# A change to a kernel

A Trainium2 kernel in Tile for eight cores. Each change is traced through the code before it is run; then its result is given, and at the end why.

## The inputs

From the reference program:

~~~python
kernel_name = 'mk_xattn_ffn_d2_seqx_r4_b1f57e'
~~~

The reference program's inputs, by name, type and shape, before any split over the cores:

~~~text
x: bfloat16 [16, 128, 256]
ctx_1024: bfloat16 [16, 128, 256]
L0_xattn_Wq: bfloat16 [256, 256]
L0_xattn_Wkv: bfloat16 [256, 512]
L0_xattn_Wout: bfloat16 [256, 256]
L0_ffn_clip_x: bfloat16 [1]
L0_ffn_clip_down: bfloat16 [1]
L0_ffn_w_gate: bfloat16 [704, 256]
L0_ffn_w_up: bfloat16 [704, 256]
L0_ffn_w_down: bfloat16 [256, 704]
L1_xattn_igate_kernel: bfloat16 [768, 4]
L1_xattn_igate_bias: bfloat16 [4]
L1_xattn_fgate_kernel: bfloat16 [768, 4]
L1_xattn_fgate_bias: bfloat16 [4]
L1_xattn_rms_scale: bfloat16 [64]
L1_ffn_gate_w: bfloat16 [256, 8]
L1_ffn_w1: bfloat16 [8, 256, 1024]
L1_ffn_w3: bfloat16 [8, 256, 1024]
L1_ffn_w2: bfloat16 [8, 1024, 256]
~~~

## The kernel

This version passes the check below. Parts that the changes do not touch are left out, as marked.

~~~python
from contextlib import ExitStack
from concourse import bass, mybir
import concourse.tile as tile
from concourse.dve_ops import TENSOR_MUL_SAT
F32 = mybir.dt.float32
BF = mybir.dt.bfloat16
F16 = mybir.dt.float16
I32 = mybir.dt.int32
U32 = mybir.dt.uint32
ACT = mybir.ActivationFunctionType
ALU = mybir.AluOpType
AX = mybir.AxisListType
P = 128
RG = [list(range(8))]
R16 = 1536.0
def input_shard_spec():
    b = (("core_a", "core_b", "hbm"), None, None)
    return {"x": b, "ctx_1024": b}
def kernel(tc, ins, outs):
    nc = tc.nc
    with ExitStack() as st:
        _body(tc, nc, ins, outs, st)
def _body(tc, nc, ins, outs, st):
    V, S, G, T, SY = nc.vector, nc.scalar, nc.gpsimd, nc.tensor, nc.sync
    big = st.enter_context(tc.sbuf_pool(name="big", bufs=1))
    kp = st.enter_context(tc.sbuf_pool(name="kp", bufs=1))
    sm = st.enter_context(tc.sbuf_pool(name="sm", bufs=1))
    front = ExitStack()
    con = front.enter_context(tc.sbuf_pool(name="con", bufs=1))
    wk = front.enter_context(tc.sbuf_pool(name="wk", bufs=2))
    x_d, c_d = ins["x"], ins["ctx_1024"]
    out = outs[0]
    S.preload_act_table_set("natural_log_exp_and_others")
    x = con.tile([P, 2, 256], BF, name="x")
    SY.dma_start(out=x[:], in_=x_d.rearrange("b p d -> p b d"))
    cx = con.tile([P, 2, 256], BF, name="cx")
    S.dma_start(out=cx[:], in_=c_d.rearrange("b p d -> p b d"))
    wkv = con.tile([P, 2, 512], BF, name="wkv")
    SY.dma_start(out=wkv[:], in_=ins["L0_xattn_Wkv"].rearrange("(k p) n -> p k n", p=P))
    wq = con.tile([P, 2, 256], BF, name="wq")
    SY.dma_start(out=wq[:], in_=ins["L0_xattn_Wq"].rearrange("(k p) n -> p k n", p=P))
    wnat = []
    for i, nm in enumerate(("L0_ffn_w_gate", "L0_ffn_w_up")):
        t = con.tile([P, 6, 256], BF, name=f"wn{i}")
        d = ins[nm]
        SY.dma_start(out=t[:, 0:5, :], in_=d[0:640, :].rearrange("(c p) h -> p c h", p=P))
        SY.dma_start(out=t[0:64, 5, :], in_=d[640:704, :])
        wnat.append(t)
    wdn = con.tile([P, 2, 704], BF, name="wdn")
    SY.dma_start(out=wdn[:], in_=ins["L0_ffn_w_down"].rearrange("(k p) n -> p k n", p=P))
    wo = con.tile([P, 2, 256], BF, name="wo")
    SY.dma_start(out=wo[:], in_=ins["L0_xattn_Wout"].rearrange("(k p) n -> p k n", p=P))
    clip = con.tile([P, 2], BF, name="clip")
    SY.dma_start(out=clip[:, 0:1], in_=ins["L0_ffn_clip_x"][:].unsqueeze(0).to_broadcast([P, 1]))
    SY.dma_start(out=clip[:, 1:2], in_=ins["L0_ffn_clip_down"][:].unsqueeze(0).to_broadcast([P, 1]))
    gk = con.tile([P, 2, 6, 4], BF, name="gk")
    SY.dma_start(out=gk[:, 0], in_=ins["L1_xattn_igate_kernel"].rearrange("(k p) h -> p k h", p=P))
    SY.dma_start(out=gk[:, 1], in_=ins["L1_xattn_fgate_kernel"].rearrange("(k p) h -> p k h", p=P))
    gb = con.tile([8, 2], BF, name="gb")
    for i, nm in enumerate(("L1_xattn_igate_bias", "L1_xattn_fgate_bias")):
        for b in range(2):
            SY.dma_start(out=gb[4 * b : 4 * b + 4, i : i + 1], in_=ins[nm][:].unsqueeze(1))
    rms = con.tile([P, 64], BF, name="rms")
    SY.dma_start(out=rms[:], in_=ins["L1_xattn_rms_scale"][:].unsqueeze(0).to_broadcast([P, 64]))
    gw = con.tile([P, 2, 8], BF, name="gw")
    SY.dma_start(out=gw[:], in_=ins["L1_ffn_gate_w"].rearrange("(k p) e -> p k e", p=P))
    moe_w = []
    for e in range(8):
        moe_w.append((
            big.tile([P, 2, 1024], BF, name=f"w1_{e}"),
            big.tile([P, 2, 1024], BF, name=f"w3_{e}"),
            big.tile([P, 8, 256], BF, name=f"w2_{e}"),
        ))
    moe_q = []
    for e in range(8):
        moe_q.append((moe_w[e][0], ins["L1_ffn_w1"][e].rearrange("(k p) f -> p k f", p=P)))
        moe_q.append((moe_w[e][1], ins["L1_ffn_w3"][e].rearrange("(k p) f -> p k f", p=P)))
        moe_q.append((moe_w[e][2], ins["L1_ffn_w2"][e].rearrange("(c p) d -> p c d", p=P)))
    last = [None]
    def moe_load(n, after=None):
        for _ in range(min(n, len(moe_q))):
            t, src = moe_q.pop(0)
            d = SY.dma_start(out=t[:], in_=src)
            if after is not None:
                tc.add_manual_dep(d.ins, after.ins.name, mybir.DependencyInfo(mybir.DependencyClass.Sync, mybir.DependencyReason.DATA), reason="pace")
                after = None
            elif last[0] is not None:
                tc.add_manual_dep(d.ins, last[0].ins.name, mybir.DependencyInfo(mybir.DependencyClass.NoSync, mybir.DependencyReason.DATA), reason="order")
            last[0] = d
    moe_load(4)
    zer = kp.tile([P, 512], BF, name="zer")
    V.memset(zer[:], 0.0)
    idb = kp.tile([P, P], BF, name="idb")
    G.memset(idb[:], 0.0)
    G.affine_select(out=idb[:], in_=idb[:], pattern=[[-1, P]], compare_op=ALU.not_equal, fill=1.0, base=0, channel_multiplier=1)
    idh = con.tile([P, P], F16, name="idh")
    G.tensor_copy(idh[:], idb[:])
    evn = con.tile([P, 2], F32, name="evn")
    G.memset(evn[:], 1.0)
    for q in range(4):
        r = slice(32 * q, 32 * q + 32)
        G.affine_select(out=evn[r, 0:1], in_=evn[r, 0:1], pattern=[[0, 1]], compare_op=ALU.is_ge, fill=0.0, base=15, channel_multiplier=-1)
        G.affine_select(out=evn[r, 1:2], in_=evn[r, 1:2], pattern=[[0, 1]], compare_op=ALU.is_ge, fill=0.0, base=-16, channel_multiplier=1)
    oh32 = con.tile([P, 8], BF, name="oh32")
# ... lines 105 to 107 left out
        G.affine_select(out=oh32[r], in_=oh32[r], pattern=[[1, 8]], compare_op=ALU.not_equal, fill=1.0, base=0, channel_multiplier=-1)
    vau = con.tile([P, 2, 16, 17], F16, name="vau")
    G.memset(vau[:, :, :, 16:17], 1.0)
    mneg = []
    for q in range(4):
        t = con.tile([P, 2, 32], BF, name=f"mneg{q}")
        G.memset(t[:], 0.0)
        mneg.append(t)
    ones = con.tile([P, P], BF, name="ones")
    V.memset(ones[:], 1.0)
    onef = con.tile([P, P], F32, name="onef")
    V.memset(onef[:], 1.0)
    noh = con.tile([40, 8], BF, name="noh")
    G.tensor_scalar(out=noh[:], in0=oh32[0:40], scalar1=-1.0, scalar2=None, op0=ALU.mult)
    M2 = con.tile([40, P], BF, name="M2")
    G.memset(M2[:], 0.0)
    A2 = con.tile([40, P], BF, name="A2")
    G.memset(A2[:], 0.0)
    tri = con.tile([P, P], BF, name="tri")
    G.affine_select(out=tri[:], in_=ones[:], pattern=[[1, P]], compare_op=ALU.is_gt, fill=0.0, base=0, channel_multiplier=-1)
    neg = con.tile([P, 4, P], BF, name="neg")
    G.affine_select(out=neg[:], in_=zer[:].rearrange("p (a b) -> p a b", a=4), pattern=[[0, 4], [1, P]], compare_op=ALU.is_ge, fill=-1e30, base=0, channel_multiplier=-1)
    ioti = con.tile([P, 256], I32, name="ioti")
    G.iota(ioti[:], pattern=[[1, 256]], base=0, channel_multiplier=0)
    iob = kp.tile([P, 256], BF, name="iob")
    G.tensor_copy(iob[:], ioti[:])
    io8 = con.tile([P, 8], F32, name="io8")
    G.tensor_copy(io8[:], ioti[:, 0:8])
    idf = con.tile([P, P], F32, name="idf")
    G.tensor_copy(idf[:], idb[:])
    hTs = [kp.tile([P, 8, 256], BF, name=f"hT{q}") for q in range(2)]
    wm = []
    for i in range(2):
        t = sm.tile([P, 6], F32, name=f"wmx{i}")
        G.memset(t[64:128, 5:6], 1.0)
        wm.append(t)
    ln_t = {}
    def ln_stats(xin, b, tag):
        if tag not in ln_t:
            ln_t[tag] = (sm.tile([P, 2, 6], F32, name=f"st6{tag}"), sm.tile([P, 2, 2], F32, name=f"mv{tag}"), sm.tile([P, 2, 1], F32, name=f"lv{tag}"), sm.tile([P, 2, 1], F32, name=f"rs{tag}"))
        st6, mv, lv, rs = ln_t[tag]
        V.bn_stats(st6[:, b], xin(b))
        V.bn_aggr(mv[:, b], st6[:, b])
    def ln_eps(bs, tag):
        st6, mv, lv, rs = ln_t[tag]
        V.tensor_scalar(out=lv[:, bs], in0=mv[:, bs, 1:2], scalar1=1e-5, scalar2=None, op0=ALU.add)
    def ln_rstd(bs, tag):
        st6, mv, lv, rs = ln_t[tag]
        S.activation(lv[:, bs], lv[:, bs], ACT.Ln)
        S.activation(rs[:, bs], lv[:, bs], ACT.Exp, scale=-0.5)
    def ln_apply(xin, dst, b, tag):
        st6, mv, lv, rs = ln_t[tag]
        V.tensor_scalar(out=dst[:, b], in0=xin(b), scalar1=mv[:, b, 0:1], scalar2=rs[:, b], op0=ALU.subtract, op1=ALU.mult)
    wT, sws, ivs, q16s = [], [], [], []
    for i in range(2):
        wT.append(con.tile([P, 2, 704], BF, name=f"wT{i}"))
        sws.append(sm.tile([P, 6], F32, name=f"sw{i}"))
        ivs.append(sm.tile([P, 6], F32, name=f"iv{i}"))
        q16s.append(con.tile([P, 6, 256], F16, name=f"q16{i}", tag=f"q16{i}"))
    dmx = sm.tile([P, 2], F32, name="dmx")
    dsc = sm.tile([P, 2], F32, name="dsc")
    div = sm.tile([P, 2], F32, name="div")
    d16 = con.tile([P, 2, 704], F16, name="d16", tag="d16")
    wdT = con.tile([P, 6, 256], BF, name="wdT")
    def w_reduce(i, part):
        lo, hi, n_p = ((0, 2, P), (2, 4, P), (4, 5, P), (5, 6, 64))[part]
        V.tensor_reduce(out=wm[i][:n_p, lo:hi], in_=wnat[i][:n_p, lo:hi], axis=AX.X, op=ALU.max, apply_absolute_value=True)
    def w_scale(i):
        V.tensor_scalar(out=sws[i][:], in0=wm[i][:], scalar1=1.0 / 127.0, scalar2=None, op0=ALU.mult)
        V.reciprocal(ivs[i][:], sws[i][:])
        for c in range(6):
            n_p = P if c < 5 else 64
            G.tensor_scalar(out=q16s[i][:n_p, c], in0=wnat[i][:n_p, c], scalar1=ivs[i][:n_p, c : c + 1], scalar2=R16, op0=ALU.mult, op1=ALU.add)
    def w_int(i):
        V.tensor_scalar(out=wnat[i][:, 0:5], in0=q16s[i][:, 0:5], scalar1=R16, scalar2=127.0, op0=ALU.subtract, op1=ALU.min)
        V.tensor_scalar(out=wnat[i][0:64, 5], in0=q16s[i][0:64, 5], scalar1=R16, scalar2=127.0, op0=ALU.subtract, op1=ALU.min)
    def d_reduce(k):
        V.tensor_reduce(out=dmx[:, k : k + 1], in_=wdn[:, k], axis=AX.X, op=ALU.max, apply_absolute_value=True)
    def d_scale():
        V.tensor_scalar(out=dsc[:], in0=dmx[:], scalar1=1.0 / 127.0, scalar2=None, op0=ALU.mult)
        V.reciprocal(div[:], dsc[:])
        for k in range(2):
            G.tensor_scalar(out=d16[:, k], in0=wdn[:, k], scalar1=div[:, k : k + 1], scalar2=R16, op0=ALU.mult, op1=ALU.add)
    def d_int():
        for k in range(2):
            V.tensor_scalar(out=wdn[:, k], in0=d16[:, k], scalar1=R16, scalar2=dsc[:, k : k + 1], op0=ALU.subtract, op1=ALU.mult)
    EN = mybir.EngineType
    cur = [None]
    def small(shape, dt, name):
        return cur[0].tile(shape, dt, name=name, tag="sml", bufs=2)
    def one(shape, dt, name):
        return cur[0].tile(shape, dt, name=name, tag="one", bufs=5)
    dum = [None]
    def warm(n):
        for _ in range(n):
            T.matmul(dum[0][:], lhsT=zer[:, 0:P], rhs=zer[:], start=True, stop=True)
    def act_copy(o, i):
        S.activation(o, i, ACT.Identity)
    def transposed(src, idt, dt, name, engines, by="k", alloc=one, out_dt=None):
        dst = [con.tile([P, 2, P], out_dt or dt, name=f"{name}{h}") for h in range(2)]
        for h in range(2):
            pt = alloc([P, 2, P], dt, f"p{name}{h}")
            for g in range(2):
                k, b = (h, g) if by == "k" else (g, h)
                T.transpose(pt[:, g], src[:, b, k * P : k * P + P], idt[:])
            engines[h](dst[h][:], pt[:])
        return dst
    def flat(t):
        return t[:].rearrange("p b n -> p (b n)")
    def w_transpose(i, k):
        pt = one([P, 704], BF, "ptw")
        for c in range(6):
            n_p = P if c < 5 else 64
            T.transpose(pt[:, c * P : c * P + n_p], wnat[i][:n_p, c, k * P : k * P + P], idb[:n_p, :n_p])
        S.activation(wT[i][:, k], pt[:], ACT.Identity)
    def d_transpose(g):
        pt = one([P, 3, 256], BF, "ptd")
        for c3 in range(3):
            c = 3 * g + c3
            n_p = P if c < 5 else 64
            for k in range(2):
                T.transpose(pt[:n_p, c3, k * P : k * P + P], wdn[:, k, c * P : c * P + n_p], idb[:])
        if g == 0:
            S.activation(wdT[:, 0:3], pt[:], ACT.Identity)
        else:
            S.activation(wdT[:, 3:5], pt[:, 0:2], ACT.Identity)
            S.activation(wdT[0:64, 5], pt[0:64, 2], ACT.Identity)
    psA = ExitStack()
    cur[0] = psA.enter_context(tc.psum_pool(name="psA", bufs=1))
    dum[0] = cur[0].tile([P, 512], F32, name="dumA")
    with tc.manual_schedule(engines={EN.PE, EN.DVE, EN.Activation}):
        warm(5)
        xb = lambda b: x[:, b]
        xn = con.tile([P, 2, 256], F16, name="xn")
# ... lines 242 to 247 left out
        kT = [con.tile([P, 2, 256], F16, name=f"kT{par}") for par in range(2)]
# ... lines 249 to 262 left out
        qT = [con.tile([P, 256], F16, name=f"qT{t}") for t in range(2)]
# ... lines 264 to 268 left out
        def v_proj(b):
            pv = small([P, 256], F32, "pv")
            for k in range(2):
                T.matmul(pv[:], lhsT=cxT[k][:, b], rhs=wkv[:, k, 256:512], start=(k == 0), stop=(k == 1))
            S.activation(vau[:, b, :, 0:16], pv[:].rearrange("p (h d) -> p h d", d=16), ACT.Identity)
        x1 = [con.tile([P, 256], F32, name=f"x1{b}") for b in range(2)]
        x1b = lambda b: x1[b][:]
        po_t = [None, None]
        def s_unit(b, g):
            bs = slice(b * P, b * P + P)
            r = slice(32 * g, 32 * g + 32)
            ps_s = one([P, 4, P], F32, "ps_s")
            for c in range(4):
                t, par = c // 2, c % 2
                T.matmul(ps_s[:, c], lhsT=qT[t][r, bs], rhs=kT[par][r, t, bs], start=True, stop=True)
            V.tensor_reduce(out=mneg[2 * b + g // 2][:, g % 2, 0:4], in_=ps_s[:], axis=AX.X, op=ALU.max, negate=True)
        def m_unit(b, u, cp):
            pm = small([P, P], BF, "pm")
            r2 = slice(64 * u, 64 * u + 64)
            T.transpose(pm[r2, :], mneg[2 * b + u][:].rearrange("p a c -> p (a c)"), idb[:])
            mT = wk.tile([P, P], BF, name="mT")
            cp(mT[r2, :], pm[r2, :])
            return mT
        def e_unit(b, g, mT):
# ... lines 293 to 300 left out
            at = wk.tile([P, 4, P], F16, name="at", bufs=4)
            def go():
                S.activation(at[:], ps_t[:], ACT.Exp, scale=0.25)
            return at, go
        def av_unit(b, g, at):
            if g == 0:
                po_t[b] = small([P, 16, 17], F32, "po")
            for c in range(4):
                h = 8 * (c // 2) + 2 * g + c % 2
                T.matmul(po_t[b][:, h], lhsT=at[:, c], rhs=vau[:, b, h], start=True, stop=True)
        def o_norm(b):
            po = po_t[b]
            rc = sm.tile([P, 16, 1], F32, name=f"rc{b}")
            V.reciprocal(rc[:], po[:, :, 16:17])
            ob = wk.tile([P, 16, 16], F16, name="ob")
            V.tensor_tensor(out=ob[:], in0=po[:, :, 0:16], in1=rc[:].to_broadcast([P, 16, 16]), op=ALU.mult)
            return ob
        def o_T(b, ob, cp):
            pt = small([P, 2, P], F16, "pto")
            oT = con.tile([P, 2, P], F16, name=f"oT{b}")
            for k in range(2):
                T.transpose(pt[:, k], ob[:].rearrange("p h d -> p (h d)")[:, k * P : k * P + P], idh[:])
            cp(oT[:], pt[:])
            return oT
        def o_proj(b, oT):
            pw = small([P, 256], F32, "pw")
            for k in range(2):
                T.matmul(pw[:], lhsT=oT[:, k], rhs=wo[:, k], start=(k == 0), stop=(k == 1))
            V.tensor_tensor(out=x1[b][:], in0=x[:, b], in1=pw[:], op=ALU.add)
        h0 = con.tile([P, 2, 256], F32, name="h0")
        ext = sm.tile([P, 2, 2], F32, name="ext")
        def extremes(b):
            V.tensor_reduce(out=ext[:, b, 0:1], in_=x1[b][:], axis=AX.X, op=ALU.max)
            V.tensor_reduce(out=ext[:, b, 1:2], in_=x1[b][:], axis=AX.X, op=ALU.min)
        sg = sm.tile([P, 2], F32, name="sg")
        sgr = sm.tile([1, 2, P], F32, name="sgr")
# ... lines 337 to 400 left out
        hm1 = sm.tile([P, 1], F32, name="hm01")
        V.tensor_reduce(out=hm1[:], in_=ext[:].rearrange("p a b -> p (a b)"), axis=AX.X, op=ALU.max, apply_absolute_value=True)
        gp = con.tile([P, 6, 2, 40], BF, name="gp")
        G.memset(gp[:], 0.0)
        gbf = sm.tile([40, 1], F32, name="gbf")
        G.memset(gbf[:], 0.0)
        for g, c0 in ((1, 0), (0, 32)):
# ... lines 408 to 419 left out
        lm0 = sm.tile([1, 1], F32, name="lm0")
        V.tensor_reduce(out=lm0[:], in_=pr0[:], axis=AX.X, op=ALU.max)
        gcx = sm.tile([40, P], F32, name="gcx")
        S.activation(gcx[:], pgx[:], ACT.Identity, bias=gbf[:])
        tc.keep_in_program_order(S.preload_act_table_set("silu_and_others"))
        V.tensor_scalar(out=sg[:], in0=sg[:], scalar1=1.0, scalar2=None, op0=ALU.add)
# ... lines 426 to 435 left out
        def exchange(lm, which):
            gm = sm.tile([1, 8], F32, name=f"gm{which}")
            with tc.collective(replica_groups=RG, shared_outs=[gm[:]], sems=1) as cc:
                (recv,) = cc.sems
                cc.remote_dma_broadcast_einops(gm[:], lm[:], remote_sem=recv, repeat="R p f -> S p (R f)")
                cc.wait_inc(recv, 16, acquire=[gm[:]])
            pg = small([P, 8], F32, "pg")
            T.matmul(pg[:], lhsT=sgr[:, which], rhs=gm[:], start=True, stop=True)
            s = sm.tile([P, 1], F32, name=f"s{which}")
            r = V.tensor_reduce(out=s[:], in_=pg[:], axis=AX.X, op=ALU.max)
            moe_load(5 if which == 0 else 24, after=r)
            iv = sm.tile([P, 1], F32, name=f"gi{which}")
            V.reciprocal(iv[:], s[:])
            return s, iv
        sx, ix = exchange(lm0, 0)
        xq = wk.tile([P, 2, 256], F16, name="xq16")
        sgu = sm.tile([P, 2, 6], F32, name="sgu")
        w_transpose(1, 1)
        V.tensor_scalar(out=xq[:], in0=h0[:], scalar1=ix[:], scalar2=R16, op0=ALU.mult, op1=ALU.add)
        V.tensor_scalar(out=xq[:], in0=xq[:], scalar1=R16 - 128.0, scalar2=R16 + 127.0, op0=ALU.max, op1=ALU.min)
        xqT = transposed(
            xq, idh, F16, "xqT",
            (lambda o, i: V.tensor_scalar(out=o, in0=i, scalar1=R16, scalar2=None, op0=ALU.subtract), lambda o, i: S.activation(o, i, ACT.Copy, bias=-R16)),
            out_dt=BF,
        )
        for i in range(2):
            V.tensor_scalar(out=sgu[:, i], in0=sws[i][:], scalar1=sx[:], scalar2=None, op0=ALU.mult)
        hh = con.tile([P, 6, 256], F32, name="hh")
        hmc = sm.tile([P, 6], F32, name="hmc")
        V.memset(hmc[:], 0.0)
        for c in range(6):
            n_p = P if c < 5 else 64
            pgu = one([P, 2, 256], F32, "pgu")
            ga = wk.tile([P, 256], F32, name="ga")
# ... lines 470 to 472 left out
            S.activation(ga[:n_p], pgu[:n_p, 0], ACT.Silu, scale=sgu[:n_p, 0, c : c + 1])
            V.tensor_tensor(out=hh[:n_p, c], in0=ga[:n_p], in1=pgu[:n_p, 1], op=ALU.mult)
            if c == 0:
                d_reduce(0)
# ... lines 477 to 479 left out
            if c > 0:
                V.tensor_reduce(out=hmc[:, c - 1 : c], in_=hh[:, c - 1], axis=AX.X, op=ALU.max, apply_absolute_value=True)
        V.tensor_reduce(out=hmc[:64, 5:6], in_=hh[:64, 5], axis=AX.X, op=ALU.max, apply_absolute_value=True)
        hm2 = sm.tile([P, 1], F32, name="hm2")
        V.tensor_tensor_reduce(out=hmc[:], in0=hmc[:], in1=sgu[:, 1], scale=1.0, scalar=0.0, op0=ALU.mult, op1=ALU.max, accum_out=hm2[:])
        warm(3)
        pr1 = small([1, P], F32, "pr")
        T.transpose(pr1[:], hm2[:], idf[:])
        lm1 = sm.tile([1, 1], F32, name="lm1")
        V.tensor_reduce(out=lm1[:], in_=pr1[:], axis=AX.X, op=ALU.max)
# ... lines 490 to 494 left out
        rm1 = con.tile([P, 64], F32, name="rm1")
        G.tensor_scalar(out=rm1[:], in0=rms[:], scalar1=1.0, scalar2=None, op0=ALU.add)
        cau = con.tile([P, 2, 4, P], F16, name="cau")
        cxh = cx[:].rearrange("p b (h d) -> p b h d", d=64)
        G.tensor_copy(cau[:, :, :, 0:64], cxh)
        for b in range(2):
            G.tensor_tensor(out=cau[:, b, :, 64:128], in0=cxh[:, b], in1=rm1[:].unsqueeze(1).to_broadcast([P, 4, 64]), op=ALU.mult)
        one8 = sm.tile([8, P], F32, name="one8")
        G.memset(one8[:], 1.0)
        oneh = sm.tile([P, 1], F16, name="oneh")
        G.memset(oneh[:], 1.0)
        for t in hTs:
            G.memset(t[:], 0.0)
        sh, ih = exchange(lm1, 1)
        hA = con.tile([P, 3, 256], F16, name="hA", tag="q160")
        hB = con.tile([P, 3, 256], F16, name="hB", tag="d16")
        hq = con.tile([P, 6, 256], BF, name="hq", tag="q161")
        shu = sm.tile([P, 6], F32, name="shu")
        x2 = [con.tile([P, 256], F32, name=f"x2{b}") for b in range(2)]
        x2b = lambda b: x2[b][:]
        V.tensor_scalar(out=shu[:], in0=sgu[:, 1], scalar1=ih[:], scalar2=None, op0=ALU.mult)
        warm(4)
        for c in range(3):
            S.activation(hA[:, c], hh[:, c], ACT.Copy, scale=shu[:, c : c + 1], bias=R16)
        tc.keep_in_program_order(S.preload_act_table_set("natural_log_exp_and_others"))
        for c in range(3, 6):
            n_p = P if c < 5 else 64
            V.tensor_scalar(out=hB[:n_p, c - 3], in0=hh[:n_p, c], scalar1=shu[:n_p, c : c + 1], scalar2=R16, op0=ALU.mult, op1=ALU.add)
        cuts = ((hB[:, 0:2], hq[:, 3:5]), (hB[0:64, 2], hq[0:64, 5]))
        for t, o in cuts:
# ... lines 525 to 527 left out
        V.tensor_scalar(out=hA[:], in0=hA[:], scalar1=R16 - 128.0, scalar2=R16 + 127.0, op0=ALU.max, op1=ALU.min)
        V.tensor_scalar(out=hq[:, 0:3], in0=hA[:], scalar1=R16, scalar2=None, op0=ALU.subtract)
        pd = [one([P, 256], F32, "pd") for b in range(2)]
        for b, half in ((0, (3, 4, 5)), (1, (3, 4, 5)), (0, (0, 1, 2)), (1, (0, 1, 2))):
            for c in half:
                n_p = P if c < 5 else 64
                T.matmul(pd[b][:], lhsT=hq[:n_p, c, b * P : b * P + P], rhs=wdT[:n_p, c], start=(c == 3), stop=(c == 2))
        def x2_add(b):
            V.scalar_tensor_tensor(out=x2[b][:], in0=pd[b][:], scalar=sh[:], in1=x1[b][:], op0=ALU.mult, op1=ALU.add)
            ln_stats(x2b, b, "c")
        qn = con.tile([P, 2, 256], F16, name="qn")
# ... lines 539 to 545 left out
        pgt = small([40, P], F32, "pgt")
        T.matmul(pgt[:], lhsT=idf[0:40, 0:40], rhs=gcx[:], start=True, stop=False)
        pD = [one([P, 4, P], F32, f"pD{b}") for b in range(2)]
        for b in range(2):
            T.matmul(pD[b][:], lhsT=idb[:], rhs=neg[:], start=True, stop=False, skip_group_check=True)
        qnT = [con.tile([P, 2, P], F16, name=f"qnT{b}") for b in range(2)]
        for b in range(2):
            if b == 1:
                ln_apply(x2b, qn, 1, "c")
            pt = small([P, 2, P], F16, "pqn") if b == 0 else one([P, 2, P], F16, "pqn")
            for k in range(2):
                T.transpose(pt[:, k], qn[:, b, k * P : k * P + P], idh[:])
            (V.tensor_copy if b == 0 else act_copy)(qnT[b][:], pt[:])
        n = 0
        for b in range(2):
            for k in range(2):
                n += 1
                T.matmul(pgt[:], lhsT=gp[:, k, b], rhs=qnT[b][:, k], start=False, stop=(n == 4))
        pS = [one([P, 2, 2, P], F32, f"pS{par}") for par in range(2)]
        for b in range(2):
            for k in range(2):
                for par in range(2):
                    r = slice(64 * par, 64 * par + 64)
                    T.matmul(pS[par][:, b, k], lhsT=cxT[k][r, b], rhs=qnT[b][r, k], start=True, stop=True)
        ab = sm.tile([8, P], F32, name="ab")
        ig = sm.tile([8, P], F32, name="ig")
# ... lines 572 to 575 left out
        lf = sm.tile([8, P], F32, name="lf")
        V.tensor_scalar(out=lf[:], in0=pgt[0:8], scalar1=0.0, scalar2=None, op0=ALU.min)
        V.tensor_tensor(out=lf[:], in0=lf[:], in1=ab[:], op=ALU.subtract)
        Cc = sm.tile([8, P], F32, name="Cc")
        V.tensor_tensor_scan(out=Cc[:], data0=one8[:], data1=lf[:], initial=0.0, op0=ALU.mult, op1=ALU.add)
        aa = sm.tile([8, P], F32, name="aa")
        V.tensor_tensor(out=aa[:], in0=ig[:], in1=Cc[:], op=ALU.subtract)
        MM = sm.tile([8, P], F32, name="MM")
        V.tensor_tensor_scan(out=MM[:], data0=aa[:], data1=aa[:], initial=-3e38, op0=ALU.max, op1=ALU.max)
        G.tensor_copy(A2[0:8, :], aa[:])
        G.tensor_tensor(out=A2[32:40, :], in0=aa[:], in1=A2[0:8, :], op=ALU.subtract)
        warm(5)
        V.tensor_copy(M2[0:8, :], MM[:])
        V.tensor_tensor(out=M2[32:40, :], in0=MM[:], in1=M2[0:8, :], op=ALU.subtract)
        mt = sm.tile([8, P], F32, name="mt")
        V.tensor_tensor(out=mt[:], in0=Cc[:], in1=MM[:], op=ALU.add)
        dT = [con.tile([P, 4, P], F32, name=f"dT{b}") for b in range(2)]
# ... lines 593 to 600 left out
        em = sm.tile([P, 2, 4], F32, name="em")
        S.activation(em[:].rearrange("p b h -> p (b h)"), pT[:], ACT.Exp, scale=-1.0)
        warm(2)
        cT = [[con.tile([P, 2, P], F16, name=f"cT{b}{par}") for par in range(2)] for b in range(2)]
        pc = [one([P, 4, P], F32, f"pc{b}") for b in range(2)]
        pnn = small([P, 2, 4], F32, "pnn")
        x3 = [kp.tile([P, 256], F32, name=f"x3{b}") for b in range(2)]
        x3b = lambda b: x3[b][:]
        sq = [wk.tile([P, 4, 64], F32, name=f"sq{b}", bufs=1) for b in range(2)]
        tt = [wk.tile([P, 4, 64], F32, name=f"tt{b}", bufs=1) for b in range(2)]
        nn = sm.tile([P, 2, 4], F32, name="nn")
        n2 = sm.tile([P, 2, 4], F32, name="n2")
        ms = [sm.tile([P, 4], F32, name=f"ms{b}") for b in range(2)]
        cf = [sm.tile([P, 4], F32, name=f"cf{b}") for b in range(2)]
# ... lines 615 to 623 left out
        V.tensor_reduce(out=ms[0][:], in_=sq[0][:], axis=AX.X, op=ALU.add)
        V.tensor_tensor(out=nn[:], in0=pnn[:], in1=em[:], op=ALU.max)
        V.tensor_scalar(out=nn[:], in0=nn[:], scalar1=1e-6, scalar2=None, op0=ALU.add)
        V.scalar_tensor_tensor(out=n2[:], in0=nn[:], scalar=64e-6, in1=nn[:], op0=ALU.mult, op1=ALU.mult)
        for b in range(2):
            if b == 1:
                V.tensor_reduce(out=ms[1][:], in_=sq[1][:], axis=AX.X, op=ALU.add)
            V.tensor_tensor(out=ms[b][:], in0=ms[b][:], in1=n2[:, b], op=ALU.add)
            S.activation(ms[b][:], ms[b][:], ACT.Ln, scale=1.0 / 64.0)
            S.activation(cf[b][:], ms[b][:], ACT.Exp, scale=-0.5)
        y = kp.tile([P, 2, 256], F16, name="y")
        def x3_mul(b):
            V.tensor_tensor(out=tt[b][:], in0=pc[b][:, :, 64:128], in1=cf[b][:].unsqueeze(2).to_broadcast([P, 4, 64]), op=ALU.mult)
        def x3_add(b):
            V.tensor_tensor(out=x3[b][:], in0=tt[b][:].rearrange("p h d -> p (h d)"), in1=x2[b][:], op=ALU.add)
            ln_stats(x3b, b, "d")
        x3_mul(0)
# ... lines 641 to 649 left out
        yT = [con.tile([P, 2, P], F16, name=f"yT{b}") for b in range(2)]
        pl = [None, None]
        for b in range(2):
            if b == 1:
                ln_apply(x3b, y, 1, "d")
            pt = one([P, 2, P], F16, f"pyT{b}")
            for k in range(2):
                T.transpose(pt[:, k], y[:, b, k * P : k * P + P], idh[:])
            (V.tensor_copy if b == 0 else act_copy)(yT[b][:], pt[:])
        for b in range(2):
            pl[b] = one([P, 8], F32, f"pl{b}")
            for k in range(2):
                T.matmul(pl[b][:], lhsT=yT[b][:, k], rhs=gw[:, k], start=(k == 0), stop=(k == 1))
        mx8 = sm.tile([P, 2, 8], F32, name="mx8")
        ix8 = sm.tile([P, 2, 8], U32, name="ix8")
# ... lines 665 to 667 left out
        ixf = sm.tile([P, 2, 2], F32, name="ixf")
        V.tensor_copy(ixf[:], ix8[:, :, 0:2])
        oh = sm.tile([P, 2, 2, 8], F32, name="oh")
        V.tensor_tensor(out=oh[:], in0=io8[:].unsqueeze(1).unsqueeze(1).to_broadcast([P, 2, 2, 8]), in1=ixf[:].unsqueeze(3).to_broadcast([P, 2, 2, 8]), op=ALU.is_equal)
        mk = sm.tile([P, 2, 8], BF, name="mk")
        V.tensor_tensor(out=mk[:], in0=oh[:, :, 0], in1=oh[:, :, 1], op=ALU.add)
        dl = sm.tile([P, 2, 1], F32, name="dl")
        V.tensor_tensor(out=dl[:], in0=mx8[:, :, 1:2], in1=mx8[:, :, 0:1], op=ALU.subtract)
# ... lines 676 to 678 left out
        wa = sm.tile([P, 2, 2], F32, name="wa")
        wi = sm.tile([P, 2, 8], F32, name="wi")
        pn = small([1, 8], F32, "pn")
        for b in range(2):
            T.matmul(pn[:], lhsT=ones[:, 0:1], rhs=mk[:, b], start=(b == 0), stop=(b == 1))
        pp = small([P, 2, 8], F32, "pp")
        T.matmul(pp[:, 0], lhsT=tri[:], rhs=mk[:, 0], start=True, stop=True)
        T.matmul(pp[:, 1], lhsT=tri[:], rhs=mk[:, 1], start=True, stop=False)
        T.matmul(pp[:, 1], lhsT=ones[:], rhs=mk[:, 0], start=False, stop=True)
        ni = sm.tile([1, 8], I32, name="ni")
        mi = sm.tile([1, 8], I32, name="mi")
        n1 = sm.tile([1, 8], F32, name="n1")
        V.tensor_scalar(out=ni[:], in0=pn[:], scalar1=1.0, scalar2=None, op0=ALU.max)
        V.tensor_scalar(out=n1[:], in0=pn[:], scalar1=128.0, scalar2=255.0, op0=ALU.is_gt, op1=ALU.mult)
        pos = sm.tile([P, 2, 8], F32, name="pos")
        V.scalar_tensor_tensor(out=pos[:], in0=pp[:], scalar=1.0, in1=mk[:], op0=ALU.add, op1=ALU.mult)
        V.tensor_scalar(out=pos[:], in0=pos[:], scalar1=-1.0, scalar2=None, op0=ALU.add)
        V.tensor_scalar(out=mi[:], in0=n1[:], scalar1=1.0, scalar2=None, op0=ALU.add)
        V.tensor_scalar(out=dl[:], in0=dl[:], scalar1=1.0, scalar2=None, op0=ALU.add)
        V.reciprocal(wa[:, :, 0:1], dl[:])
        V.tensor_scalar(out=wa[:, :, 1:2], in0=wa[:, :, 0:1], scalar1=-1.0, scalar2=1.0, op0=ALU.mult, op1=ALU.add)
        V.tensor_tensor(out=oh[:], in0=oh[:], in1=wa[:].unsqueeze(3).to_broadcast([P, 2, 2, 8]), op=ALU.mult)
        V.tensor_tensor(out=wi[:], in0=oh[:, :, 0], in1=oh[:, :, 1], op=ALU.add)
        psA.close()
    front.close()
    wk = st.enter_context(tc.sbuf_pool(name="wk2", bufs=2))
    slots = {}
    consts = {}
    def const(en, v):
        if (en, v) not in consts:
            r = en.alloc_register(f"c{v}")
            en.reg_mov(r, v)
            consts[en, v] = r
        return consts[en, v]
    def shapes(en, src, name, dims):
        rv = [en.alloc_register(f"{name}{q}") for q in range(8)]
        one_, cs = const(en, 1), [(const(en, a), const(en, b)) for a, b in dims]
        en.load(rv, src[:])
        res = []
        for a, b in cs:
            slot = slots.get(en, 0)
            slots[en] = slot + 8
            regs = [en.shape_register(slot + q) for q in range(8)]
            for g in range(0, 8, 4):
                en.move_shape(regs[g : g + 4], [[(one_, rv[q]), (a, b), (one_, one_), (one_, one_)] for q in range(g, g + 4)])
            res.append(regs)
        return res
    def select(e):
        Se = wk.tile([P, 2, 256], BF, name="Se")
        for b in range(2):
            V.tensor_scalar(out=Se[:, b], in0=iob[:], scalar1=pos[:, b, e : e + 1], scalar2=None, op0=ALU.is_equal)
        return Se
    Ses = {0: select(0)}
    rt, ra, rv = {}, {}, {}
    (rt["n"],) = shapes(T, ni, "n", ((1, 1),))
    (rv["n"],) = shapes(V, ni, "n", ((256, 2),))
    (ra["n"],) = shapes(S, ni, "n", ((256, 2),))
    (rt["m"],) = shapes(T, mi, "m", ((1, 1),))
    (ra["m"],) = shapes(S, mi, "m", ((1, 1),))
    with tc.psum_pool(name="ps2", bufs=1) as ps:
        acc = ps.tile([P, 2, 256], F32, name="acc")
        T.matmul(acc[:].rearrange("p b d -> p (b d)"), lhsT=zer[:, 0:P], rhs=zer[:], start=True, stop=True, skip_group_check=True)
        def gather(e):
            Se = Ses.pop(e) if e in Ses else select(e)
            pg = ps.tile([P, 2, 256], F32, name="pg", bufs=1)
            for k in range(2):
                for b in range(2):
                    T.matmul(pg[:, k].shape_from_register(rt["n"][e]), lhsT=y[:, b, k * P : k * P + P], rhs=Se[:, b].shape_from_register(rt["n"][e]), start=(b == 0), stop=(b == 1))
            yg = wk.tile([P, 2, 256], BF, name="yg")
            V.tensor_copy(yg[:].shape_from_register(rv["n"][e]), pg[:].shape_from_register(rv["n"][e]))
            return yg
        def scat(e):
            Sw = wk.tile([P, 2, 256], BF, name="Sw")
            for b in range(2):
                V.tensor_scalar(out=Sw[:, b], in0=iob[:], scalar1=pos[:, b, e : e + 1], scalar2=wi[:, b, e : e + 1], op0=ALU.is_equal, op1=ALU.mult)
            pt = ps.tile([P, 2, 2, P], BF, name="pst", tag="s", bufs=2)
            for sb in range(2):
                for b in range(2):
                    T.transpose(pt[:, sb, b], Sw[:, b, sb * P : sb * P + P], idb[:])
            ST = wk.tile([P, 2, 2, P], BF, name="ST")
            S.activation(ST[:], pt[:], ACT.Copy)
            return ST
        def up(e, cp, yg, hT):
            pa = ps.tile([P, 2, 2, 256], F32, name="pa", tag="a", bufs=2)
            for i in range(2):
                for ch in range(2):
                    c = 2 * cp + ch
                    for k in range(2):
                        T.matmul(pa[:, i, ch].shape_from_register(rt["n"][e]), lhsT=moe_w[e][i][:, k, c * P : c * P + P], rhs=yg[:, k].shape_from_register(rt["n"][e]), start=(k == 0), stop=(k == 1))
            sl = wk.tile([P, 2, 256], BF, name="sl")
            S.activation(sl[:].shape_from_register(ra["n"][e]), pa[:, 0].shape_from_register(ra["n"][e]), ACT.Silu)
            V.custom_op(
                TENSOR_MUL_SAT,
                out=hT[:, 2 * cp : 2 * cp + 2, 0:255].shape_from_register(rv["n"][e]),
                in0=pa[:, 1, :, 0:255].shape_from_register(rv["n"][e]),
                in1=sl[:, :, 0:255].shape_from_register(rv["n"][e]),
                s0=3.38e38,
                s1=-3.38e38,
            )
        def down(e, hT, po, c0, c1):
            for c in range(c0, c1):
                T.matmul(po[:, 0], lhsT=hT[:, c, 0:P], rhs=moe_w[e][2][:, c], start=(c == 0), stop=(c == 7), skip_group_check=True)
            for c in range(c0, c1):
                T.matmul(po[:, 1].shape_from_register(rt["m"][e]), lhsT=hT[:, c, P : 2 * P], rhs=moe_w[e][2][:, c].shape_from_register(rt["m"][e]), start=(c == 0), stop=(c == 7), skip_group_check=True)
        def scatter(e, ST, po):
            oe = wk.tile([P, 2, 256], BF, name="oe")
            V.tensor_copy(oe[:, 0], po[:, 0])
            S.activation(oe[:, 1].shape_from_register(ra["m"][e]), po[:, 1].shape_from_register(ra["m"][e]), ACT.Copy)
            for b in range(2):
                T.matmul(acc[:, b], lhsT=ST[:, 0, b], rhs=oe[:, 0], start=False, stop=(e == 7), skip_group_check=True)
            for b in range(2):
                T.matmul(acc[:, b].shape_from_register(rt["m"][e]), lhsT=ST[:, 1, b], rhs=oe[:, 1].shape_from_register(rt["m"][e]), start=False, stop=(e == 7), skip_group_check=True)
        yg = gather(0)
        prev = None
        for e in range(9):
            if e < 8:
                hT = hTs[e % 2]
                up(e, 0, yg, hT)
                ST = scat(e)
            if prev is not None:
                pe_, hp, STp = prev
                po = ps.tile([P, 2, 256], F32, name="po2", tag="s", bufs=2)
                down(pe_, hp, po, 0, 8)
            if e < 8:
                up(e, 1, yg, hT)
                up(e, 2, yg, hT)
                ygn = gather(e + 1) if e < 7 else None
            if prev is not None:
                scatter(pe_, STp, po)
            if e < 8:
                up(e, 3, yg, hT)
                prev = (e, hT, ST)
                yg = ygn
        yo = kp.tile([P, 2, 256], BF, name="yo")
        for b in range(2):
            V.tensor_tensor(out=yo[:, b], in0=x3[b][:], in1=acc[:, b], op=ALU.add)
        every = wk.tile([P, 8, 512], BF, name="every", bufs=1)
        with tc.collective(replica_groups=RG, shared_outs=[every[:]], sems=1) as cc:
            (recv,) = cc.sems
            cc.remote_dma_broadcast_einops(every[:], yo[:].rearrange("p b d -> p (b d)"), remote_sem=recv, repeat="R p f -> S p R f")
            cc.wait_inc(recv, 16, acquire=[every[:]])
        SY.dma_start(out=out.rearrange("(r b) p d -> p r b d", r=8), in_=every[:].rearrange("p r (b d) -> p r b d", b=2))
~~~

## The check

Each version is built for the chip and then run in the instruction-level simulator with its race detector on. The run must end, and the outputs must be finite and agree with the reference within bounds. A version can fail by a data race, a semaphore race, a deadlock, NaN or inf, wrong values, a read of memory that it has not written, or a refusal by the build. The simulator fills memory that was never written with NaN and refuses most reads of bytes that still belong to an earlier tile. Tile gives a tile its slot at its first write; tiles of one tag take their slots in the order in which the code first writes them, while other ready work may be reordered; a deadlock over slots is found when the kernel is built. The race detector takes semaphore waits and drains, with what follows from them, as order. Queue order serves between TensorE's matmuls and transposes, except in the row-tile case below; on another engine it does not order a compute instruction's write after an earlier compute instruction's read, whatever the distance. It also counts as data races, when nothing orders them, two engines on one PSUM bank and 32-partition quadrant, reads included; two matmuls from different row tiles of one tiling mode into one bank and quadrant; and two Pool instructions in which different Q7 cores both read or both write the same 16 partitions, the cores being counted from each operand's start partition. A wait on an engine's compute instruction covers its earlier compute instructions. Most reads of SBUF or PSUM bytes last written under another tensor's name are refused, padding included.

## Change 1, to the kernel above

~~~diff
--- before.py
+++ after.py
@@ -2,6 +2,8 @@
 from concourse import bass, mybir
 import concourse.tile as tile
 from concourse.dve_ops import TENSOR_MUL_SAT
+from concourse.kernels.custom_comms.operand import DstId, remote_transfer
+from concourse.libnrt import TRN2_NUM_CORES_PER_NODE, PhysicalAddress, get_dma_mask_from_physical, logical_to_physical_core_id
 F32 = mybir.dt.float32
 BF = mybir.dt.bfloat16
 F16 = mybir.dt.float16
@@ -13,6 +15,11 @@
 P = 128
 RG = [list(range(8))]
 R16 = 1536.0
+ARMS = 2 * TRN2_NUM_CORES_PER_NODE
+def route(arm):
+    first = arm.logical - arm.logical % 8
+    phys = [logical_to_physical_core_id(first + r, arm.node_id_4 & 1, trn_type="TRN2") for r in range(8)]
+    return arm.logical % 8, phys[0], [get_dma_mask_from_physical(p, phys[0]) for p in phys]
 def input_shard_spec():
     b = (("core_a", "core_b", "hbm"), None, None)
     return {"x": b, "ctx_1024": b}
@@ -133,7 +140,7 @@
     G.tensor_copy(iob[:], ioti[:])
     io8 = con.tile([P, 8], F32, name="io8")
     G.tensor_copy(io8[:], ioti[:, 0:8])
-    idf = con.tile([P, P], F32, name="idf")
+    idf = kp.tile([P, P], F32, name="idf")
     G.tensor_copy(idf[:], idb[:])
     hTs = [kp.tile([P, 8, 256], BF, name=f"hT{q}") for q in range(2)]
     wm = []
@@ -503,8 +510,6 @@
         G.memset(one8[:], 1.0)
         oneh = sm.tile([P, 1], F16, name="oneh")
         G.memset(oneh[:], 1.0)
-        for t in hTs:
-            G.memset(t[:], 0.0)
         sh, ih = exchange(lm1, 1)
         hA = con.tile([P, 3, 256], F16, name="hA", tag="q160")
         hB = con.tile([P, 3, 256], F16, name="hB", tag="d16")
@@ -689,7 +694,7 @@
         mi = sm.tile([1, 8], I32, name="mi")
         n1 = sm.tile([1, 8], F32, name="n1")
         V.tensor_scalar(out=ni[:], in0=pn[:], scalar1=1.0, scalar2=None, op0=ALU.max)
-        V.tensor_scalar(out=n1[:], in0=pn[:], scalar1=128.0, scalar2=255.0, op0=ALU.is_gt, op1=ALU.mult)
+        V.tensor_scalar(out=n1[:], in0=pn[:], scalar1=128.0, scalar2=127.0, op0=ALU.is_gt, op1=ALU.mult)
         pos = sm.tile([P, 2, 8], F32, name="pos")
         V.scalar_tensor_tensor(out=pos[:], in0=pp[:], scalar=1.0, in1=mk[:], op0=ALU.add, op1=ALU.mult)
         V.tensor_scalar(out=pos[:], in0=pos[:], scalar1=-1.0, scalar2=None, op0=ALU.add)
@@ -723,40 +728,44 @@
                 en.move_shape(regs[g : g + 4], [[(one_, rv[q]), (a, b), (one_, one_), (one_, one_)] for q in range(g, g + 4)])
             res.append(regs)
         return res
-    def select(e):
-        Se = wk.tile([P, 2, 256], BF, name="Se")
-        for b in range(2):
-            V.tensor_scalar(out=Se[:, b], in0=iob[:], scalar1=pos[:, b, e : e + 1], scalar2=None, op0=ALU.is_equal)
-        return Se
-    Ses = {0: select(0)}
     rt, ra, rv = {}, {}, {}
-    (rt["n"],) = shapes(T, ni, "n", ((1, 1),))
-    (rv["n"],) = shapes(V, ni, "n", ((256, 2),))
-    (ra["n"],) = shapes(S, ni, "n", ((256, 2),))
-    (rt["m"],) = shapes(T, mi, "m", ((1, 1),))
-    (ra["m"],) = shapes(S, mi, "m", ((1, 1),))
-    with tc.psum_pool(name="ps2", bufs=1) as ps:
+    ots = []
+    for q in range(2):
+        t = wk.tile([P, 2, 256], BF, name=f"ot{q}", bufs=1)
+        G.memset(t[:], 0.0)
+        ots.append(t)
+    every = wk.tile([P, 7, 512], BF, name="every", bufs=1)
+    G.memset(every[:], 0.0)
+    ps = st.enter_context(tc.psum_pool(name="ps2", bufs=1))
+    with tc.manual_schedule(engines={EN.PE, EN.DVE, EN.Activation}):
         acc = ps.tile([P, 2, 256], F32, name="acc")
-        T.matmul(acc[:].rearrange("p b d -> p (b d)"), lhsT=zer[:, 0:P], rhs=zer[:], start=True, stop=True, skip_group_check=True)
-        def gather(e):
-            Se = Ses.pop(e) if e in Ses else select(e)
-            pg = ps.tile([P, 2, 256], F32, name="pg", bufs=1)
+        def select(e):
+            Se = wk.tile([P, 2, 256], BF, name="Se")
+            for b in range(2):
+                V.tensor_scalar(out=Se[:, b], in0=iob[:], scalar1=pos[:, b, e : e + 1], scalar2=None, op0=ALU.is_equal)
+            return Se
+        def weigh(e):
+            Sw = wk.tile([P, 2, 256], BF, name="Sw")
+            for b in range(2):
+                V.tensor_scalar(out=Sw[:, b], in0=iob[:], scalar1=pos[:, b, e : e + 1], scalar2=wi[:, b, e : e + 1], op0=ALU.is_equal, op1=ALU.mult)
+            return Sw
+        def gather(e, Se):
+            pg = ps.tile([P, 2, 256], F32, name="pg")
             for k in range(2):
                 for b in range(2):
                     T.matmul(pg[:, k].shape_from_register(rt["n"][e]), lhsT=y[:, b, k * P : k * P + P], rhs=Se[:, b].shape_from_register(rt["n"][e]), start=(b == 0), stop=(b == 1))
             yg = wk.tile([P, 2, 256], BF, name="yg")
             V.tensor_copy(yg[:].shape_from_register(rv["n"][e]), pg[:].shape_from_register(rv["n"][e]))
             return yg
-        def scat(e):
-            Sw = wk.tile([P, 2, 256], BF, name="Sw")
+        def turn(e, Sw):
+            pt = ps.tile([P, 2, 2, P], BF, name="pst", tag="s", bufs=1)
             for b in range(2):
-                V.tensor_scalar(out=Sw[:, b], in0=iob[:], scalar1=pos[:, b, e : e + 1], scalar2=wi[:, b, e : e + 1], op0=ALU.is_equal, op1=ALU.mult)
-            pt = ps.tile([P, 2, 2, P], BF, name="pst", tag="s", bufs=2)
-            for sb in range(2):
-                for b in range(2):
-                    T.transpose(pt[:, sb, b], Sw[:, b, sb * P : sb * P + P], idb[:])
-            ST = wk.tile([P, 2, 2, P], BF, name="ST")
-            S.activation(ST[:], pt[:], ACT.Copy)
+                T.transpose(pt[:, 0, b], Sw[:, b, 0:P], idb[:])
+            for b in range(2):
+                T.matmul(pt[:, 1, b].shape_from_register(rt["m"][e]), lhsT=Sw[:, b, P : 2 * P], rhs=idb[:].shape_from_register(rt["m"][e]), is_transpose=True, start=True, stop=True)
+            ST = wk.tile([P, 2, 2, P], BF, name="ST", bufs=3)
+            S.activation(ST[:, 0], pt[:, 0], ACT.Copy)
+            S.activation(ST[:, 1].shape_from_register(ra["m"][e]), pt[:, 1].shape_from_register(ra["m"][e]), ACT.Copy)
             return ST
         def up(e, cp, yg, hT):
             pa = ps.tile([P, 2, 2, 256], F32, name="pa", tag="a", bufs=2)
@@ -775,46 +784,88 @@
                 s0=3.38e38,
                 s1=-3.38e38,
             )
-        def down(e, hT, po, c0, c1):
-            for c in range(c0, c1):
-                T.matmul(po[:, 0], lhsT=hT[:, c, 0:P], rhs=moe_w[e][2][:, c], start=(c == 0), stop=(c == 7), skip_group_check=True)
-            for c in range(c0, c1):
-                T.matmul(po[:, 1].shape_from_register(rt["m"][e]), lhsT=hT[:, c, P : 2 * P], rhs=moe_w[e][2][:, c].shape_from_register(rt["m"][e]), start=(c == 0), stop=(c == 7), skip_group_check=True)
-        def scatter(e, ST, po):
-            oe = wk.tile([P, 2, 256], BF, name="oe")
-            V.tensor_copy(oe[:, 0], po[:, 0])
-            S.activation(oe[:, 1].shape_from_register(ra["m"][e]), po[:, 1].shape_from_register(ra["m"][e]), ACT.Copy)
+        def down(e, hT):
+            po = ps.tile([P, 2, 256], F32, name="po2")
+            for d in range(2):
+                for c in range(8):
+                    T.matmul(po[:, d].shape_from_register(rt["n"][e]), lhsT=moe_w[e][2][:, c, d * P : d * P + P], rhs=hT[:, c].shape_from_register(rt["n"][e]), start=(c == 0), stop=(c == 7))
+            return po
+        def lower(e, po):
+            V.tensor_copy(ots[e % 2][:].shape_from_register(rv["n"][e]), po[:].shape_from_register(rv["n"][e]))
+        def back(e):
+            ot = ots[e % 2]
+            pt = ps.tile([P, 2, 2, P], BF, name="pot", tag="s", bufs=1)
+            for d in range(2):
+                T.transpose(pt[:, 0, d], ot[:, d, 0:P], idb[:])
+            for d in range(2):
+                T.matmul(pt[:, 1, d].shape_from_register(rt["m"][e]), lhsT=ot[:, d, P : 2 * P], rhs=idb[:].shape_from_register(rt["m"][e]), is_transpose=True, start=True, stop=True)
+            oe = wk.tile([P, 2, 2, P], BF, name="oe", bufs=3)
+            S.activation(oe[:, 0], pt[:, 0], ACT.Copy)
+            S.activation(oe[:, 1].shape_from_register(ra["m"][e]), pt[:, 1].shape_from_register(ra["m"][e]), ACT.Copy)
+            return oe
+        def scatter(e, ST, oe):
             for b in range(2):
-                T.matmul(acc[:, b], lhsT=ST[:, 0, b], rhs=oe[:, 0], start=False, stop=(e == 7), skip_group_check=True)
-            for b in range(2):
-                T.matmul(acc[:, b].shape_from_register(rt["m"][e]), lhsT=ST[:, 1, b], rhs=oe[:, 1].shape_from_register(rt["m"][e]), start=False, stop=(e == 7), skip_group_check=True)
-        yg = gather(0)
-        prev = None
-        for e in range(9):
-            if e < 8:
-                hT = hTs[e % 2]
-                up(e, 0, yg, hT)
-                ST = scat(e)
-            if prev is not None:
-                pe_, hp, STp = prev
-                po = ps.tile([P, 2, 256], F32, name="po2", tag="s", bufs=2)
-                down(pe_, hp, po, 0, 8)
-            if e < 8:
-                up(e, 1, yg, hT)
-                up(e, 2, yg, hT)
-                ygn = gather(e + 1) if e < 7 else None
-            if prev is not None:
-                scatter(pe_, STp, po)
-            if e < 8:
-                up(e, 3, yg, hT)
-                prev = (e, hT, ST)
+                T.matmul(acc[:, b], lhsT=ST[:, 0, b], rhs=oe[:, 0].rearrange("p d t -> p (d t)"), start=False, stop=(e == 7), skip_group_check=True)
+                T.matmul(acc[:, b].rearrange("p (d t) -> p d t", d=2).shape_from_register(rt["mm"][e]), lhsT=ST[:, 1, b], rhs=oe[:, 1].shape_from_register(rt["mm"][e]), start=False, stop=(e == 7), skip_group_check=True)
+        (rt["n"],) = shapes(T, ni, "n", ((1, 1),))
+        Se = select(0)
+        (rv["n"],) = shapes(V, ni, "n", ((256, 2),))
+        (ra["n"],) = shapes(S, ni, "n", ((256, 2),))
+        yg = gather(0, Se)
+        rt["m"], rt["mm"] = shapes(T, mi, "m", ((1, 1), (128, 2)))
+        (ra["m"],) = shapes(S, mi, "m", ((128, 2),))
+        for b in range(2):
+            T.matmul(acc[:, b], lhsT=idf[:], rhs=x3[b][:], start=(b == 0), stop=False, skip_group_check=True)
+        Sw = None
+        STs, oes, hTl = {}, {}, {}
+        for e in range(8):
+            hT = hTs[e % 2]
+            up(e, 0, yg, hT)
+            if e > 1:
+                scatter(e - 2, STs.pop(e - 2), oes.pop(e - 2))
+            if e == 0:
+                Sw = weigh(0)
+            if e < 7:
+                Se = select(e + 1)
+            up(e, 1, yg, hT)
+            if e > 0:
+                po = down(e - 1, hTs[(e - 1) % 2])
+            up(e, 2, yg, hT)
+            if e > 0:
+                lower(e - 1, po)
+            if e < 7:
+                ygn = gather(e + 1, Se)
+            STs[e] = turn(e, Sw)
+            up(e, 3, yg, hT)
+            if e > 0:
+                oes[e - 1] = back(e - 1)
+            if e < 7:
+                Sw = weigh(e + 1)
                 yg = ygn
+        scatter(6, STs[6], oes[6])
+        lower(7, down(7, hTs[1]))
+        scatter(7, STs[7], back(7))
         yo = kp.tile([P, 2, 256], BF, name="yo")
-        for b in range(2):
-            V.tensor_tensor(out=yo[:, b], in0=x3[b][:], in1=acc[:, b], op=ALU.add)
-        every = wk.tile([P, 8, 512], BF, name="every", bufs=1)
-        with tc.collective(replica_groups=RG, shared_outs=[every[:]], sems=1) as cc:
-            (recv,) = cc.sems
-            cc.remote_dma_broadcast_einops(every[:], yo[:].rearrange("p b d -> p (b d)"), remote_sem=recv, repeat="R p f -> S p R f")
-            cc.wait_inc(recv, 16, acquire=[every[:]])
-        SY.dma_start(out=out.rearrange("(r b) p d -> p r b d", r=8), in_=every[:].rearrange("p r (b d) -> p r b d", b=2))
+        V.tensor_copy(yo[:, 0], acc[:, 0])
+        V.tensor_copy(yo[:, 1], acc[:, 1])
+    with tc.collective(replica_groups=RG, shared_outs=[every[:]], sems=1) as cc:
+        (recv,) = cc.sems
+        for arm in tc.SwitchCoreId([mybir.EngineType.Pool], n=ARMS):
+            me, to, masks = route(arm)
+            if me == 0:
+                cc.wait_entry_barrier(synchronizes=[every[:]])
+                cc.wait_inc(recv, sum(m.bit_count() for m in masks[1:]), acquire=[every[:]])
+            else:
+                pa = PhysicalAddress.from_phys(to)
+                cc.remote_dma_fused([
+                    remote_transfer(
+                        dst_ids=[DstId(rid=pa.rid, pnc=pa.pnc)],
+                        dma_engine_mask=masks[me],
+                        remote_sem=recv.sem,
+                        src=yo[:].rearrange("p b d -> p (b d)"),
+                        dst=every[:, me - 1],
+                    )
+                ])
+    for b in range(2):
+        S.dma_start(out=out[b], in_=yo[:, b])
+    SY.dma_start(out=out[2:16].rearrange("(r b) p d -> p r b d", r=7), in_=every[:].rearrange("p r (b d) -> p r b d", b=2))
~~~

### Trace

1. The diff in order.
 - Imports, `ARMS` and `route`: compute the core's rank, rank 0's physical id and the DMA masks.
 - `idf` moves from `con` to `kp` (512 bytes per partition).
 - The two `hTs` memsets go.
 - `n1` is scaled by 127 instead of 255, so `mi` changes.
 - New tiles `ot0`, `ot1` and `every` [P,7,512], zeroed by Pool. The PSUM pool `ps2` now lives on `st`, and the MoE code sits in a manual schedule.
 - `gather` takes its `Se`; `scat` splits into `weigh` and `turn`; `down` gives a transposed result; `lower` and `back` are new; `scatter` uses the new shape `rt["mm"]`.
 - `acc` is seeded with `idf` times `x3`. Loop order is new.
 - `yo` is copied from `acc`. The broadcast becomes a send to rank 0 only, with two kinds of output DMA.

2. `idf`. Written by `G.tensor_copy(idf[:], idb[:])`, now under a `kp` name that outlives `front`. The later read `lhsT=idf[:]` in the seed is of the same live tile, with fp32 on both operands. Legal and written.

3. `hTs` without memset. Would `down` read unwritten columns? `up` writes `hT[:, 2 * cp : 2 * cp + 2, 0:255].shape_from_register(rv["n"][e])`: dims (256,2) and (1,n), so n columns of two chunks; four calls fill eight chunks. `down` uses `rhs=hT[:, c].shape_from_register(rt["n"][e])`, n columns of each chunk, as moving operand. The old `lhsT=hT[:, c, P : 2 * P]`, which needed zeros, is gone. Same n on both sides, so the memset is no longer needed. Parity: `hTs[0]` is written at e=0, read by `down(0)` in trip 1, rewritten at e=2.

4. `mi`. `n1` is 127 when n>128, else 0; plus 1 gives m=128 or m=1. `ni` is at least 1. T loads `ni`, `mi` and builds n, m and mm: (1,m) with (1,1), and (1,m) with (128,2). S builds m as (1,m),(128,2). These fit 128-column halves: the constant change agrees with the new layout.

5. PSUM. `acc` 2 KiB is one bank, `pg` one, `pa` 4 KiB times two bufs is four, tag `s` 1 KiB padded to one, `po2` one: 1+1+4+1+1 = 8 banks. It fits exactly. Tag `s` with one buf: the order is turn(0), turn(1), back(0), turn(2), back(1), and so on; each is followed directly by its two ACT copies, ahead of the next first write in code order. No cycle arises. `po2`: `down(e-1)` is followed by `lower(e-1)` within the same trip, before the next `down`.

6. Seed of `acc`. `start=(b == 0)`: b=0 clears the bits of the bank on all four quadrants and writes columns 0-255. b=1 has no start and finds its bits clear, so it overwrites, as the Trainium skill's PSUM page states. Later `start=False` matmuls add. Could another group clear them? `pg`, `po2`, `pa` and `s` lie in other banks. In `down`, d=1's start clears d=0's bits only after d=0's eight matmuls are done; its data stays. Sound.

7. `lower` and `back`. `lower` writes n columns of each half of `ot`. `back` reads `lhsT=ot[:, d, P : 2 * P]`, all 128 columns as stationary operand. With n=64 those columns come from `G.memset(t[:], 0.0)`, so they are written. The moving operand `idb` is cut to m columns, so the output is slots on 128 partitions by m columns. `oe[:, 1]` gets columns 0..m-1 of each d; for m=1, two elements. `scatter` reads `rhs=oe[:, 1].shape_from_register(rt["mm"][e])`, the same elements. For an odd count of 2-byte transpose elements, the skill's PSUM page has the partner half-word zeroed, which harms nothing here.

8. `turn`. `Sw` is written in full (256 columns per b) by `weigh`. The upper half is produced by `T.matmul(pt[:, 1, b].shape_from_register(rt["m"][e]), lhsT=Sw[:, b, P : 2 * P], rhs=idb[:].shape_from_register(rt["m"][e]), is_transpose=True, ...)`: slots on partitions, m token columns. Then `S.activation(ST[:, 1].shape_from_register(ra["m"][e]), ...)` writes m columns for each b. With m=1 only `ST[:, 1, 0, 0]` and `ST[:, 1, 1, 0]` get a value; `ST[:, 1, b, 1:128]` do not. Who writes them before the first read? The old `scat` did `S.activation(ST[:], pt[:], ACT.Copy)`, all 512 columns. In the new code no memset of `ST` exists: it is `wk.tile(..., bufs=3)`, and only these two activations write it.

9. The read. `scatter` has `lhsT=ST[:, 1, b]` with no shape register: all 128 token columns are loaded as weights, although `rhs` is cut to (1,m),(128,2). In trip e=2, `scatter(0, ...)` loads `ST[:, 1, 0, 0:128]` of the first slot. With n[0]≤128, columns 1 to 127 were never written under that name. Does a zero product rescue it? `oe[:, 1]` holds zeros there, but a read of unwritten bytes is refused, and NaN times 0 is NaN anyway. `wk2` is opened after `front.close()`, so the slot can also lie on old `con` or `wk` bytes, still another tile's.

10. Could n>128 fill it? There are 256 tokens with two experts each: 512 picks over eight experts, 64 on average. At most three experts can exceed 128 (4·129 = 516). Slots 0, 1 and 2 get experts 0, 1 and 2 first, so all three of these would need over 128 on every core. With m=128, dims (1,128),(128,2) write everything; that case is out of reach for ordinary routing.

11. Output. `yo` is copied from `acc` by V. Rank 0 waits for the sum of the mask bits of the seven senders and acquires `every`; sender `me` writes `every[:, me - 1]`, disjoint. On other ranks `every` holds the Pool zeros, so the DMA reads written bytes. `out[0:2]` comes from `yo`, `out[2:16]` from `every`. How the unprinted helpers count increments is not shown, and this is met later than trip 2 in any case. Space: `every` shrinks by 1 KiB, `ot` adds 2 KiB and a third `ST` and `oe` buffer about 2 KiB, well inside the freed front pools.

12. Weighing. `e_unit` and the other omitted lines are not touched. The pieces for `hT`, `acc`, banks and tags hold. The partial write of `ST[:, 1]` against its full stationary read is certain on every schedule for usual routing and is met at the first `scatter`, in trip 2. The forecast is a refused read of bytes never written or left by an earlier tile; NaN would be the other face of the same fault.

Verdict before the run: it reads memory that it has not written, or goes out of bounds (chance of passing: 7 in 100).

### Result

The version read memory that it had not written, or went out of bounds.

~~~text
concourse.bass_interp.WorkerFailure: Worker process crashed during simulation: 1 (exit code 1), 2 (exit code 1), 3 (exit code 1), 4 (exit code 1), 5 (exit code 1), 6 (exit code 1), 7 (exit code 1), 8 (exit code 1)
Worker 1 raised RuntimeError: Attempt to read data for sbuf tensor ST_1219 (id: 220) accessed memory that's potentially conflicting with
- onef_216 (line 125, id: 54)
- noh_218 (line 127, id: 55)
- M2_220 (line 129, id: 56)
~~~

## Trying a fix

Steps 8 and 9 found it: ST_1219 is the tile that `scatter` loads whole as weights, and onef_216, noh_218 and M2_220 are former `con` tiles under its unwritten columns. A full write per expert is needed; one memset would leave stale weights after a 128-column expert.

~~~diff
--- before.py
+++ after.py
@@ -763,8 +763,8 @@
                 T.transpose(pt[:, 0, b], Sw[:, b, 0:P], idb[:])
             for b in range(2):
-                T.matmul(pt[:, 1, b].shape_from_register(rt["m"][e]), lhsT=Sw[:, b, P : 2 * P], rhs=idb[:].shape_from_register(rt["m"][e]), is_transpose=True, start=True, stop=True)
+                T.transpose(pt[:, 1, b], Sw[:, b, P : 2 * P], idb[:])
             ST = wk.tile([P, 2, 2, P], BF, name="ST", bufs=3)
             S.activation(ST[:, 0], pt[:, 0], ACT.Copy)
-            S.activation(ST[:, 1].shape_from_register(ra["m"][e]), pt[:, 1].shape_from_register(ra["m"][e]), ACT.Copy)
+            S.activation(ST[:, 1], pt[:, 1], ACT.Copy)
             return ST
         def up(e, cp, yg, hT):
~~~

Both halves of `ST` are now written before `scatter` loads them, and for n up to 128 the upper half is exact zeros, so old finite values in `ot` add nothing. `oe[:, 1]` is still read only in the m columns written. Banks, slots and SBUF totals stay the same. The remaining risk lies in what the stop hid: the increment count and ordering of the send to rank 0. That risk is moderate. Chance of passing: 79 in 100.

The patched version passed the check.

The run confirms that full-width writes of `ST[:, 1]` close the refused read, and no second fault shows; it was not run on a chip. The patch cures the fault and adds no order. It gives up the register cut in `turn`, which `back` keeps. "A full write per expert is needed" is too strong: three fixed `ST` tiles zeroed once would also do, if `oe[:, 1]` were kept at zero for every expert with m=1, since finite old weights times zero add nothing.

## Why change 1 failed

The deciding rule is the check's: most reads of bytes last written under another tensor's name are refused, this load of `ST` as weights among them. It counts the bytes that `lhsT=ST[:, 1, b]` loads, and `rt["mm"]` cuts only `rhs` and the output. Before the change `S.activation(ST[:], pt[:], ACT.Copy)` wrote all 512 columns for each expert.

On a chip the harm is unclear and not run. For m=1 the `oe[:, 1]` rows are zero unless an earlier expert sharing that `ots` buffer exceeded 128, so finite leftovers usually vanish; a NaN pattern, or such an earlier expert, would spoil `acc`.

The trace in hindsight. The forecast was right, and steps 8 and 9 decided it.

Step 10 is false in "Slots 0, 1 and 2 get experts 0, 1 and 2 first, so all three of these would need over 128" as an escape. With three at most above 128 (4·129 = 516 > 512), at least five experts have m=1. Expert 3's `ST` would then read bytes written under expert 0's tile, which is refused too. No routing escapes.

Recounted and sound: 8 PSUM banks, 512 columns, 1 KiB less for `every`, 2 KiB more for `ots`.

The doubt in step 11 over the count helpers did not turn into a fault: the patched version leaves those lines unchanged and passes.

To carry over. When a change cuts an evacuation to a register-held shape, compare it with every reader of that tile, matmul stationary operands above all, which here load full width while only the moving operand and output are cut.
